# A change to a kernel

A Trainium2 kernel in raw Bass for eight cores. Each change is traced through the code before it is run; then its result is given, and at the end why.

## The inputs

From the reference program:

~~~python
kernel_name = 'mk_cond_seq_d1_seqx_r2_6d04ed'
~~~

The reference program's inputs, by name, type and shape, before any split over the cores:

~~~text
x: float32 [16, 512, 512]
cond_1024: float32 [16, 512]
L0_cond_ln1_w: float32 [512]
L0_cond_ln1_b: float32 [512]
L0_cond_ln2_w: float32 [512]
L0_cond_ln2_b: float32 [512]
L0_cond_wq: float32 [512, 512]
L0_cond_bq: float32 [512]
L0_cond_wk: float32 [512, 512]
L0_cond_bk: float32 [512]
L0_cond_wv: float32 [512, 512]
L0_cond_bv: float32 [512]
L0_cond_wo: float32 [512, 512]
L0_cond_bo: float32 [512]
L0_cond_wt_attn: float32 [512, 1024]
L0_cond_bt_attn: float32 [1024]
L0_cond_wt_ffn: float32 [512, 1024]
L0_cond_bt_ffn: float32 [1024]
L0_cond_w1: float32 [512, 2048]
L0_cond_b1: float32 [2048]
L0_cond_w2: float32 [2048, 512]
L0_cond_b2: float32 [512]
~~~

## The kernel

This version passes the check below. Parts that the changes do not touch are left out, as marked.

~~~python
from contextlib import ExitStack
import concourse.bass as bass
from concourse import mybir
ALU = mybir.AluOpType
ACT = mybir.ActivationFunctionType
AX = mybir.AxisListType
F32 = mybir.dt.float32
F32R = mybir.dt.float32r
P = 128
HI, LO = 0, 1
PASSES = [(HI, HI), (HI, LO), (LO, HI)]
Q_LO, Q_HI, K_HI, K_LO = range(4)
STACK_PARTS = [slice(Q_HI, K_HI + 1), slice(Q_LO, K_HI + 1, 2), slice(Q_HI, K_LO + 1, 2)]
EPS = 1e-5
DMA = 16
VECS = ("ln1_w", "ln1_b", "ln2_w", "ln2_b", "bq", "bk", "bv", "bt_attn", "bt_ffn", "b1")
def r(ap):
    return ap.bitcast(F32R)
def wait(eng, sem, value):
    if value > 0:
        eng.wait_ge(sem, value)
def conditioned_layer(nc, x, condT_in, vecs, wq, wk, wv, wo, bo, wt_attn, wt_ffn, w1, w2, b2, out):
    NB, T, D = x.shape
    KF = w1.shape[0]
    HD = 32
    NH = D // HD
    TT = T // P
    KD = D // P
    HG = P // HD
    NG = NH // HG
    RING = 8
    SUB = 4
    VW = 2 * HD + 1
    HALF = D // 2
# ... lines 35 to 43 left out
    def at(name, shape, offset):
        return nc.alloc_sbuf_tensor_at(name, shape, F32, offset=offset)
# ... lines 46 to 50 left out
    def sb(name, shape):
        n = 4
        for s in shape[1:]:
            n *= s
        return at(name, shape, take(n))
# ... lines 56 to 61 stand in the diff
    minus_half = sb("minus_half", [P, TT])
    stats = sb("stats", [P, TT, 6])
    mean_var = sb("mean_var", [P, TT, 2])
    neg_mean = sb("neg_mean", [P, TT])
    var_eps = sb("var_eps", [P, TT])
    rstd = sb("rstd", [P, TT])
    xz = sb("xz", [P, TT, D])
    xt = sb("xt", [P, T])
# ... lines 70 to 75 stand in the diff
    W_BYTES, FRING, RAW = 2 * KD * D * 4, 5, 4
    AHEAD = 3
    assert FRING == AHEAD + 2
    qkv_place = take(3 * W_BYTES)
    w_at = {n: at(f"w_{n}", [P, 2, KD, D], qkv_place + i * W_BYTES) for i, n in enumerate("kqv")}
    w_at["o"] = w_o
    w1_ring = at("w1_ring", [P, FRING, 2, KD, P], qkv_place)
    w2_ring = at("w2_ring", [P, FRING, 2, D], qkv_place + FRING * 2 * D * 4)
    raw = at("raw", [P, RAW, D], qkv_place + 2 * FRING * 2 * D * 4)
    assert 2 * FRING * 2 * D * 4 + RAW * D * 4 <= 3 * W_BYTES
    TILE = T * 4
    p_place, pf_place, halves_place, attnT_place = take(8 * TILE), take(4 * TILE), take(4 * TILE), take(8 * TILE)
    p_hi = at("p_hi", [P, 4, T], p_place)
    p_lo = at("p_lo", [P, 4, T], p_place + 4 * TILE)
    p_full = at("p_full", [P, 4, T], pf_place)
# ... lines 91 to 96 stand in the diff
    attnT = at("attnT", [P, 2, NG, T], attnT_place)
# ... lines 98 to 106 stand in the diff
    head_ones = sb("head_ones", [P, P])
# ... lines 108 to 113 stand in the diff
    zrows = staging
    lnT, fnT = [attnT, xnT], [xnT, attnT]
    hid, hid_full = p_hi, p_full
    with ExitStack() as whole:
        def sem(name):
            return whole.enter_context(nc.semaphore(name))
        st_pair, s_pair = (whole.enter_context(nc.psum_tensor(f"{name}_pair", [P, 2, 512], F32)) for name in ("st", "s"))
        ps = [pair[:, e, :] for pair in (st_pair, s_pair) for e in range(2)]
# ... lines 122 to 133 stand in the diff
        moments_done, rstd_done, z_done = sem("moments_done"), sem("rstd_done"), sem("z_done")
        x_turned, xt_copied, xn_hi, xn_lo = sem("x_turned"), sem("xt_copied"), sem("xn_hi"), sem("xn_lo")
        qk_ready, qk_hi, qk_lo = sem("qk_ready"), sem("qk_hi"), sem("qk_lo")
        stack_landed = [sem(f"stack_landed{i}") for i in range(RING)]
        v_ready, v_hi, v_lo = sem("v_ready"), sem("v_hi"), sem("v_lo")
        o_ready = sem("o_ready")
        s_ready, max_done = sem("s_ready"), sem("max_done")
        neg_turned, neg_copied = sem("neg_turned"), sem("neg_copied")
        neg_landed = [sem(f"neg_landed{i}") for i in range(2)]
        st_ready, exp_done, av_done = sem("st_ready"), sem("exp_done"), sem("av_done")
        split_dve, split_pool = sem("split_dve"), sem("split_pool")
        u_copied, halves_added, normed = sem("u_copied"), sem("halves_added"), sem("normed")
        halves_landed = [sem(f"halves_landed{i}") for i in range(2)]
        sum_landed = [sem(f"sum_landed{i}") for i in range(2)]
        recip_full, recip_hi, recip_done = sem("recip_full"), sem("recip_hi"), sem("recip_done")
        recip_row_landed, recip_spread = sem("recip_row_landed"), sem("recip_spread")
        head_ones_step = sem("head_ones_step")
        attn_hi, attn_lo = sem("attn_hi"), sem("attn_lo")
        resid_landed, resid_ready, res_done = sem("resid_landed"), sem("resid_ready"), sem("res_done")
        fstats_done, fmv_done, fmoments_done = sem("fstats_done"), sem("fmv_done"), sem("fmoments_done")
        frstd_done, fz_done, f_turned = sem("frstd_done"), sem("fz_done"), sem("f_turned")
        ft_copied, fn_hi, fn_lo, b2_added = sem("ft_copied"), sem("fn_hi"), sem("fn_lo"), sem("b2_added")
        fw_landed = [sem(f"fw_landed{i}") for i in range(RAW)]
# ... lines 157 to 164 stand in the diff
                 ("k", 0, 3, whole_slot(3)), ("q", 0, 3, whole_slot(4)), ("v", 0, 3, whole_slot(5)),
                 ("o", -1, 0, [24, 25, 27]), ("o", -1, 1, [28, 30, 31]), ("o", -1, 2, [33, 34, 36]),
                 ("o", -1, 3, [37, 38, 40]), ("k", 1, 0, whole_slot(9)), ("q", 1, 0, whole_slot(10)),
# ... lines 168 to 174 stand in the diff
                return SPREAD[i]
            return FIRST.get((kind, n), slots) if b == -1 else slots
# ... lines 177 to 183 stand in the diff
                return 18
            return unit_slots(b, i)[-1] + 1
        TURNS = sorted([(36 if t == 8 else SUB * t + 1, "neg", (t + 2) // NH, (t + 2) % NH // 2) for t in range(0, NH, 2)]
                       + [(23, "x", 1, 0), (27, "x", 1, 1), (30, "x", 1, 2), (34, "x", 1, 3)]
                       + [(50, "f", -1, 0), (51, "f", -1, 1), (53, "f", -1, 2), (54, "f", -1, 3)]
                       + [(32, "recip", 0, 0), (46, "recip", 0, 1), (62, "recip", 0, 2), (14, "recip", -1, 3)])
        ATTN_AT = [{37: (0, 0), 51: (0, 1)}, {3: (-1, 2), 18: (-1, 3), 47: (0, 0), 54: (0, 1)}]
# ... lines 191 to 202 stand in the diff
        FW_SPLIT_AT = {52: 0, 57: 2, 58: 1, 60: 3, 62: 4}
        FIRST_ORDER = [0, 2, 1, 3, 4, 5]
# ... lines 205 to 208 left out
        O_STEP = {4 + n: n for n in range(TT)}
        RES_STEP = {5 + n: n for n in range(TT)}
# ... lines 211 to 220 stand in the diff
        RESID_AT = {4: 0, 6: 1, 8: 2, 10: 3}
        MOMENTS2_AT, ROWS2_AT = 44, [47, 47, 48, 48]
        UNMAXED = NH * NB - 4
        def halves_for(bb, g):
# ... lines 225 to 230 stand in the diff
            return n % SUB in POOL_KT[n // 64]
        def tile_split(eng, n):
# ... lines 233 to 286 left out
        def out_projection(pe, bank, n, part):
            for m in range(4 * part, 4 * part + 4):
                g, j = m // 3, m % 3
                a, c = PASSES[j]
                last = pe.matmul(bank[:], r(attnT[:, a, g, n * P:(n + 1) * P]), r(w_o[:, c, g, :]),
# ... lines 292 to 301 left out
        with nc.Block() as block:
            @block.tensor
            def _(pe):
# ... lines 305 to 320 stand in the diff
                    if part == 0:
                        wait(pe, *bank_freed(b, i))
# ... lines 323 to 325 left out
                    if kind in "qk":
                        if kind == "k" and n == 0:
                            wait(pe, xn_lo, KD * bb + part + 1)
                        for j, (a, c) in enumerate(PASSES):
                            last = pe.matmul(bank[:], r(w_at[kind][:, a, part, n * P:(n + 1) * P]),
# ... lines 331 to 334 left out
                    elif kind == "v":
                        half, tile = n // 2, 2 * (n % 2) + part // 2
                        o = bank[:, (part // 2) * HALF:(part // 2 + 1) * HALF]
                        for k in (2 * (part % 2), 2 * (part % 2) + 1):
                            for j, (a, c) in enumerate(PASSES):
                                last = pe.matmul(o, r(lnT[bb][:, a, k, tile * P:(tile + 1) * P]),
                                                 r(w_at["v"][:, c, k, half * HALF:(half + 1) * HALF]),
                                                 start=(k == 0 and j == 0), stop=(k == KD - 1 and j == 2))
                        if part == 3:
                            last.then_inc(v_ready, 1)
                    else:
                        if n == 0 and part == 0:
                            wait(pe, attn_lo, NG * (bb + 1))
                        last = out_projection(pe, bank, n, part)
                        if part == 2:
                            last.then_inc(o_ready, 1)
                def attend(b, live, tau):
                    rel, h, kt = lagging(tau, 3)
                    if rel in live:
# ... lines 354 to 360 stand in the diff
                            if last_heads:
# ... lines 362 to 368 left out
                def up(i, parts=range(KD)):
# ... lines 370 to 377 left out
                    for k in parts:
                        if c == 0:
                            wait(pe, fn_lo, KD * b + k + 1)
                        for j, (a, d) in enumerate(PASSES):
                            last = pe.matmul(HB[i % 2][:], r(w1_ring[:, i % FRING, a, k, :]), r(fnT[b][:, d, k, :]),
# ... lines 383 to 389 left out
                def one_pass(b, live):
# ... lines 391 to 393 left out
                    for tau in range(64):
# ... lines 395 to 403 left out
                        if rel in live and tau % 2 == 0:
# ... lines 405 to 407 left out
                            for e in range(2):
                                pe.matmul(S[e][:], r(stack[0:96, 0, h % RING, (s + e) * P:(s + e + 1) * P]),
                                          r(stack[0:96, 1, h % RING, :]), start=True, stop=True).then_inc(s_ready, 1)
                        if s == 2:
                            attend(b, live, tau)
                        for i, (_, rel, _, _) in enumerate(UNITS):
                            for part, slot in enumerate(unit_slots(b, i)):
                                if slot == tau and rel in live:
                                    project(b, i, part)
                        for i, (when, kind, rel, n) in enumerate(TURNS):
                            if when != tau or rel not in live or (kind == "x" and b == -1):
                                continue
# ... lines 420 to 431 stand in the diff
                                bank = f_bank(n) if kind == "f" else TR
                                if bank is TR:
# ... lines 434 to 436 left out
                                    wait(pe, ft_copied, n - 1)
# ... lines 438 to 448 stand in the diff
                            up(*UP_AT[tau])
# ... lines 450 to 468 stand in the diff
                    wait(pe, hid_lo, i + 1)
# ... lines 470 to 474 left out
                    for q in range(TT):
                        if c == 0 and b:
                            wait(pe, acc_read, TT * (b - 1) + q + 1)
                        for j, (a, d) in enumerate(PASSES):
                            last = pe.matmul(ACC[q][:], r(hid[:, 2 * (i % 2) + a, q * P:(q + 1) * P]),
# ... lines 480 to 485 left out
                for i in range(STEPS + 1):
# ... lines 487 to 498 left out
                    if i in O_STEP:
# ... lines 500 to 504 left out
                        for part in range(3):
                            last = out_projection(pe, TB[n % 2], n, part)
                        last.then_inc(o_ready, 1)
                    if i in TURN_STEP:
# ... lines 509 to 513 left out
                        for q in range(TT):
                            last = pe.transpose(TB[f % 2][:, q * P:(q + 1) * P], zrows[:, q, f * P:(f + 1) * P], ident[:])
                        last.then_inc(f_turned, 1)
            @block.scalar
            def _(act):
                def round_weight(n, h):
                    hi, _, words = w_piece(n, h)
                    act.wait_ge(w_landed[n, h], DMA)
                    act.activation(r(hi), words, ACT.Copy).then_inc(w_hi_done, 1)
                def round_fw(j):
                    hi, _, words = fw_piece(j)
# ... lines 525 to 528 left out
                        downs(act, j // 2 - FRING + 1)
# ... lines 530 to 540 stand in the diff
                    if kind in "qk":
# ... lines 542 to 550 stand in the diff
                        wait(act, av_done, 64 * bb - 32 if n < 2 else 64 * bb)
                        k, h = 2 * (n % 2), 8 * (n // 2)
                        act.activation(r(v_op[:, k:k + 2, h:h + 8, 0:HD]),
                                       bank[:].rearrange("p (k h e) -> p k h e", k=2, h=8), ACT.Copy).then_inc(v_hi, 1)
                def copy_u(bb, h):
                    wait(act, av_done, 64 * bb + SUB * h + 4)
                    wait(act, halves_landed[h % 2], 2 * DMA * (8 * bb + h // 2))
                    wait(act, sum_landed[h % 2], DMA * (8 * bb + h // 2))
                    act.activation(u_sb[:, h % 2, :], u_bank(NH * bb + h)[0:VW, :], ACT.Copy).then_inc(u_copied, 1)
                def attention_hi(bb, g):
# ... lines 561 to 565 left out
                    act.activation(r(attnT[:, HI, g, :]), halves_for(bb, g)[:, 0, :], ACT.Identity,
                                   bias=vec[:, col["bv"] + g:col["bv"] + g + 1]).then_inc(attn_hi, 1)
                def modulate_second(b, f, bank):
                    wait(act, f_turned, KD * b + f + 1)
                    wait(act, st_ready, 64 * NB - 16)
                    act.activation(f_mod[:, f, :], bank[:], ACT.Identity, bias=mod[:, 1, 1, f, b:b + 1],
                                   scale=mod[:, 1, 0, f, b:b + 1]).then_inc(ft_copied, 1)
                def one_pass(b, live):
                    if b == 0:
                        act.wait_ge(w_lo_done, len(W_PIECES))
                    for tau in range(64):
                        t, s = tau // SUB, tau % SUB
                        for when, kind, rel, n in TURNS:
# ... lines 579 to 585 left out
                            elif kind == "x" and b >= 0:
                                wait(act, x_turned, KD * bb + n + 1)
                                wait(act, xn_lo, KD * bb + n)
                                act.activation(xt[:], TR[:], ACT.Identity, bias=mod[:, 0, 1, n, bb:bb + 1],
                                               scale=mod[:, 0, 0, n, bb:bb + 1]).then_inc(xt_copied, 1)
                        for when, kind, rel, f in TURNS:
                            if kind == "f" and when + F_LAG == tau and rel in live:
                                if f == 0:
                                    act.wait_ge(mod_done, 2)
                                modulate_second(b + rel, f, f_bank(f))
                        if 0 in live:
# ... lines 597 to 599 left out
                            act.activation(r(p_hi[:, tau % 4, :]), ST[tau % 2][:], ACT.Exp, scale=SCALE)
# ... lines 601 to 603 left out
                                copy_u(b + rel, h)
# ... lines 605 to 612 stand in the diff
                            if evacuated_at(b, i) == tau and rel in live and kind != "o":
# ... lines 614 to 617 left out
                def modulate_first(f):
# ... lines 619 to 629 stand in the diff
                modulate_first(2)
                modulate_first(3)
                passes(one_pass)
                for i in range(STEPS):
# ... lines 634 to 637 left out
                    if i < 2:
                        tile_split(act, 64 * NB - SUB + i)
                    act.activation(hid_full[:, i % 2, :], HB[i % 2][:], ACT.Gelu,
                                   bias=vec[:, col["b1"] + i % KF:col["b1"] + i % KF + 1]).then_inc(gelu_done, 1)
# ... lines 642 to 645 left out
                    if i + AHEAD < STEPS:
                        round_fw(2 * (i + AHEAD))
# ... lines 648 to 669 stand in the diff
                    dve.tensor_tensor(r(lo), words, hi, ALU.subtract).then_inc(fw_lo, 1)
                def split_first_fw(j):
                    hi, lo, words = fw_piece(j)
                    dve.wait_ge(fw_landed[j % RAW], DMA * (j // RAW + 1))
                    dve.tensor_copy(r(hi), words).then_inc(fw_hi_first, 1)
                    dve.wait_ge(fw_hi_first, FIRST_ORDER.index(j) + 1)
                    dve.tensor_tensor(r(lo), words, hi, ALU.subtract).then_inc(fw_lo_first, 1)
                def split_turned(hi_done, lo_done, to, b, f, tile):
                    dve.tensor_copy(r(to[:, HI, f, :]), tile[:]).then_inc(hi_done, 1)
                    wait(dve, hi_done, KD * b + f + 1)
                    dve.tensor_tensor(r(to[:, LO, f, :]), tile[:], to[:, HI, f, :], ALU.subtract).then_inc(lo_done, 1)
# ... lines 681 to 693 left out
                def evacuate(b, i):
                    kind, rel, n, _ = UNITS[i]
                    bank, bb = G[i % 2], b + rel
# ... lines 697 to 704 stand in the diff
                        dve.tensor_tensor(r(v_op[:, k:k + 2, h:h + 8, HD:2 * HD]),
                                          bank[:].rearrange("p (k h e) -> p k h e", k=2, h=8),
                                          v_op[:, k:k + 2, h:h + 8, 0:HD], ALU.subtract).then_inc(v_lo, 1)
                    else:
                        residual(bb, n, bank)
                def split_probabilities(b, live, tau):
                    rel, h, kt = lagging(tau, 1)
                    n = 64 * (b + rel) + SUB * h + kt
                    if rel in live and not splits_on_pool(n):
                        wait(dve, exp_done, n + 1)
                        dve.tensor_tensor(r(p_lo[:, kt, :]), p_full[:, kt, :], p_hi[:, kt, :],
                                          ALU.subtract).then_inc(split_dve, 1)
# ... lines 717 to 736 left out
                def one_pass(b, live):
                    for tau in range(64):
# ... lines 739 to 766 left out
                        for when, kind, rel, f in TURNS:
# ... lines 768 to 775 left out
                            elif kind == "f" and tau == when + F_LAG + 1:
# ... lines 777 to 780 left out
                                split_turned(fn_hi, fn_lo, fnT[bb], bb, f, f_mod[:, f, :])
# ... lines 782 to 785 left out
                            reciprocals(b + rel, g)
# ... lines 787 to 794 stand in the diff
                            if i == 0:
                                dve.wait_ge(frstd_done, 1)
                                for h in range(NH - HG, NH):
                                    wait(dve, stack_landed[h % RING], 3 * DMA * 2 * NB)
                            dve.tensor_scalar(zrows[:, i, :], res[0][:, i, :], neg_mean[:, i:i + 1], rstd[:, i:i + 1],
                                              ALU.add, ALU.mult).then_inc(fz_done, 1)
# ... lines 801 to 808 left out
                for i in range(TT):
# ... lines 810 to 819 stand in the diff
                        split_probabilities(NB, {-1}, 0)
                    if i in DONE_STEP:
                        b = DONE_STEP[i]
                        for q in range(TT):
                            wait(dve, acc_ready, TT * b + q + 1)
                            wait(dve, b2_added, TT * b + q + 1)
                            dve.tensor_tensor(res[b][:, q, :], ACC[q][:], res[b][:, q, :], ALU.add).then_inc(acc_read, 1)
# ... lines 827 to 858 left out
            def _(pool):
# ... lines 860 to 868 left out
                def normal_rows(i, rows_in, rows_out, z):
                    pool.tensor_scalar(rows_out[:, i, :], rows_in[:, i, :], neg_mean[:, i:i + 1], rstd[:, i:i + 1],
                                       ALU.add, ALU.mult).then_inc(z, 1)
                def second_rows(bb, i):
                    if i == 0:
                        for h in range(NH - HG, NH):
                            wait(pool, stack_landed[h % RING], 3 * DMA * 2 * NB)
                        wait(pool, f_turned, KD * bb)
                    normal_rows(i, res[bb], zrows, fz_done)
# ... lines 878 to 884 stand in the diff
                    pool.tensor_tensor(res[bb][:, i, :], res[bb][:, i, :], b2_b[:], ALU.add).then_inc(b2_added, 1)
                def split_probabilities(b, live, tau):
                    rel, h, kt = lagging(tau, 1)
                    n = 64 * (b + rel) + SUB * h + kt
                    if rel in live and splits_on_pool(n):
                        wait(pool, exp_done, n + 1)
                        pool.tensor_tensor(r(p_lo[:, kt, :]), p_full[:, kt, :], p_hi[:, kt, :],
                                           ALU.subtract).then_inc(split_pool, 1)
                def split_weight(n, h):
                    hi, lo, words = w_piece(n, h)
                    pool.wait_ge(w_hi_done, W_PIECES.index((n, h)) + 1)
                    pool.tensor_tensor(r(lo), words, hi, ALU.subtract).then_inc(w_lo_done, 1)
                def add_halves(bb, g):
                    for i in range(2):
# ... lines 899 to 904 stand in the diff
                                   pattern=[[-1, P]], channel_multiplier=1).then_inc(ident_done, 1)
                pool.memset(head_ones_raw[:], 0.0).then_inc(head_ones_step, 1)
                for part in range(2):
                    pool.wait_ge(head_ones_step, part + 1)
                    pool.affine_select(out=head_ones_raw[:], in_=head_ones_raw[:], compare_op=ALU.not_equal,
                                       fill=1.0, base=-ROW - HG * part, pattern=[[-1, HG], [0, HD]],
# ... lines 911 to 948 left out
            def _(sp):
                def heads_out(bb, h):
                    j, g = h % HG, h // HG
                    wait(sp, u_copied, NH * bb + h + 1)
                    wait(sp, recip_done, NG * bb + g)
                    sp.dma_start(sums[16 * j:16 * j + 16, :], u_sb[2 * HD:VW, h % 2, :]).then_inc(sum_landed[h % 2], DMA)
                    if j == 0 and (bb, g) == (NB - 1, 2):
                        wait(sp, qk_ready, 2 * KD * NB)
                        wait(sp, v_ready, 4 * NB)
                    elif j == 0:
                        wait(sp, attn_lo, NG * bb + g - 1)
# ... lines 960 to 969 stand in the diff
                    for part in range(2):
                        sp.dma_start(rows[ROW + HG * part:ROW + HG * (part + 1), 1, :],
                                     recips[:, 1 + part, :]).then_inc(recip_row_landed, DMA)
                def load_fw(j):
                    i, c = j // 2, j // 2 % KF
                    if j >= RAW:
                        fw_split(sp, j - RAW)
                    words = raw[:, j % RAW, :]
                    if j % 2 == 0:
                        sp.dma_start(words.rearrange("p (k n) -> p k n", k=KD), w1[c]).then_inc(fw_landed[j % RAW], DMA)
# ... lines 980 to 985 left out
                def one_pass(b, live):
                    for tau in range(64):
# ... lines 988 to 994 left out
                        for when, kind, rel, n in TURNS:
                            if kind == "neg" and when + 2 == tau and rel in live:
                                bb = b + rel
                                wait(sp, neg_copied, 8 * bb + n + 1)
                                h = 2 * n % RING
                                sp.dma_start(stack[96:97, 0, h:h + 2, :].rearrange("a h t -> a (h t)"), rows[ROW:ROW + 2 * TT, 0, n % 2 * P:(n % 2 + 1) * P]
                                             ).then_inc(neg_landed[n % 2], DMA)
                        for rel, h in STACK_AT[b].get(tau, ()):
                            if rel not in live:
                                continue
                            bb, g, j = b + rel, h // HG, h % HG
                            wait(sp, qk_lo, 2 * KD * bb + 2 * g + 2)
# ... lines 1007 to 1013 stand in the diff
                                heads_out(b + rel, h)
                        if tau - 1 in RECIP_AT and RECIP_AT[tau - 1][0] in live:
                            recip_rows(b + RECIP_AT[tau - 1][0], RECIP_AT[tau - 1][1])
                        if b == NB - 1 and tau in FW_LOAD_AT:
                            if FW_LOAD_AT[tau] == 0:
                                wait(sp, qk_ready, 2 * KD * NB)
                                wait(sp, v_ready, 4 * NB)
                            load_fw(FW_LOAD_AT[tau])
# ... lines 1022 to 1040 stand in the diff
                        load_fw(RAW + 3)
                        heads_out(NB - 1, NH - 2)
# ... lines 1043 to 1048 left out
                    if i == 4:
                        wait(sp, attn_lo, NG * NB)
                        sp.dma_start(res[1], x_v[1]).then_inc(resid_landed, DMA)
# ... lines 1052 to 1062 left out
def kernel(**inputs):
# ... lines 1064 to 1067 left out
    D = x.shape[2]
# ... lines 1069 to 1080 left out
    for core in range(CORES):
# ... lines 1082 to 1088 left out
~~~

## The check

Each version is built for the chip and then run in the instruction-level simulator with its race detector on. The run must end, and the outputs must be finite and agree with the reference within bounds. A version can fail by a data race, a semaphore race, a deadlock, NaN or inf, wrong values, a read of memory that it has not written, or a refusal by the build. The simulator fills memory that was never written with NaN and refuses most reads of bytes that still belong to an earlier tile.

## Change 1, to the kernel above

~~~diff
--- before.py
+++ after.py
@@ -56,6 +56,7 @@
     ident = sb("ident", [P, P])
     vec = sb("vec", [P, n_vec])
     condT = sb("condT", [P, KD, NB])
+    t_sum = sb("t_sum", [P, 2, 2, KD, NB])
     one_plus = sb("one_plus", [P, 2, KD, NB])
     shift_part = sb("shift_part", [P, 2, 2, KD, NB])
     mod = sb("mod", [P, 2, 2, KD, NB])
@@ -70,6 +71,7 @@
     xnT_place = take(2 * KD * T * 4)
     xnT = at("xnT", [P, 2, KD, T], xnT_place)
     staging = sb("staging", [P, 4, T])
+    ones_row = sb("ones_row", [1, P])
     bo_b = sb("bo_b", [P, D])
     b2_b = sb("b2_b", [P, D])
     w_o = sb("w_o", [P, 2, KD, D])
@@ -91,6 +93,7 @@
     u_place = take(2 * TILE)
     u_sb = at("u_sb", [VW, 2, T], u_place)
     rows = at("rows", [P, 2, T], u_place)
+    bias_rows = at("bias_rows", [1, 2, D], u_place)
     ROW = 96
     halves = at("halves", [P, 2, 2, T], halves_place)
     third_halves = at("third_halves", [P, 2, T], qkv_place + (FRING - 1) * 2 * D * 4)
@@ -98,9 +101,8 @@
     wt_raw = [[at(f"wt_raw_attn{h}", [P, KD, D], p_place + h * 4 * TILE) for h in range(2)],
               [at(f"wt_raw_ffn{h}", [P, KD, D], xnT_place + h * 4 * TILE) for h in range(2)]]
     w_raw = {"k": at("w_raw_k", [P, 2, KD, HALF], pf_place), "q": at("w_raw_q", [P, 2, KD, HALF], halves_place),
-             "v": at("w_raw_v", [P, 2, KD, HALF], p_place), "o": at("w_raw_o", [P, 2, KD, HALF], p_place + 4 * TILE)}
-    recip_b = sb("recip_b", [P, T])
-    t_rows = [[at(f"t_rows_attn{h}", [NB, D], attnT_place + h * TILE) for h in range(2)], [xt, recip_b]]
+             "v": at("w_raw_v", [P, 2, KD, HALF], xnT_place), "o": at("w_raw_o", [P, 2, KD, HALF], p_place + 4 * TILE)}
+    staging_second = at("staging_second", [P, 4, T], xnT_place + 4 * TILE)
     sums = sb("sums", [HG * 16, T // 16])
     recips = sb("recips", [HG * 16, 3, T // 16])
     head_ones_raw = sb("head_ones_raw", [P, P])
@@ -108,6 +110,7 @@
     neg_max = sb("neg_max", [P, 2, 2, TT])
     stack_place = take(2 * RING * T * 4)
     stack = at("stack", [P, 2, RING, T], stack_place)
+    xt_second = at("xt_second", [P, T], stack_place)
     f_mod = at("f_mod", [P, KD, T], stack_place)
     v_op = sb("v_op", [P, TT, NH, VW])
     res = [xz, halves[:].rearrange("p g c t -> p (g c) t")]
@@ -122,12 +125,13 @@
         ps += [whole.enter_context(nc.psum_tensor(f"ps{i}", [P, 512], F32)) for i in range(4, 8)]
         ST, S, G, TR, U = ps[0:2], ps[2:4], ps[4:6], ps[6], ps[7]
         ACC, HB, TB = ps[0:4], ps[4:6], ps[6:8]
-        vec_landed, cond_landed, bias_landed = sem("vec_landed"), sem("cond_landed"), sem("bias_landed")
+        vec_landed, cond_landed, bias_landed = sem("vec_landed"), sem("cond_landed"), [sem(f"bias_landed{i}") for i in range(2)]
+        row_ones_done, bias_spread, bias_copied = sem("row_ones_done"), sem("bias_spread"), sem("bias_copied")
         wt_landed = [[[sem(f"wt_landed{i}_{h}_{k}") for k in range(0, KD, 2)] for h in range(2)] for i in range(2)]
         w_landed = {(n, h): sem(f"w_landed_{n}{h}") for n in "kqvo" for h in range(2)}
         x0_landed = [sem(f"x0_landed{i}") for i in range(2)]
         ident_zero, ident_done, half_done, ones_done = sem("ident_zero"), sem("ident_done"), sem("half_done"), sem("ones_done")
-        t_ready, t_copied, t_turned = sem("t_ready"), sem("t_copied"), sem("t_turned")
+        t_ready, t_summed = sem("t_ready"), sem("t_summed")
         mod_step, mod_done = sem("mod_step"), sem("mod_done")
         w_hi_done, w_lo_done = sem("w_hi_done"), sem("w_lo_done")
         x_landed, stats_done, mv_done = sem("x_landed"), sem("stats_done"), sem("mv_done")
@@ -157,8 +161,8 @@
         fw_hi_first, fw_lo_first, fw_hi, fw_lo = sem("fw_hi_first"), sem("fw_lo_first"), sem("fw_hi"), sem("fw_lo")
         h_ready, gelu_done, hid_hi, hid_lo = sem("h_ready"), sem("gelu_done"), sem("hid_hi"), sem("hid_lo")
         down_done, acc_ready, acc_read, out_stored = sem("down_done"), sem("acc_ready"), sem("acc_read"), sem("out_stored")
-        W_PIECES = [("k", 0), ("q", 0), ("v", 0), ("k", 1), ("q", 1), ("v", 1), ("o", 0), ("o", 1)]
-        W_SPLIT_AT = {36: ("v", 0), 41: ("k", 1), 45: ("q", 1), 47: ("v", 1), 48: ("o", 0), 49: ("o", 1)}
+        W_PIECES = [("k", 0), ("q", 0), ("v", 0), ("k", 1), ("v", 1), ("q", 1), ("o", 0), ("o", 1)]
+        W_SPLIT_AT = {36: ("v", 0), 41: ("k", 1), 45: ("v", 1), 49: ("q", 1), 51: ("o", 0), 54: ("o", 1)}
         def whole_slot(t):
             return [SUB * t + s for s in range(SUB)]
         UNITS = [("k", 0, 2, whole_slot(0)), ("q", 0, 2, whole_slot(1)), ("v", 0, 2, whole_slot(2)),
@@ -168,7 +172,7 @@
                  ("v", 1, 0, whole_slot(11)), ("k", 1, 1, whole_slot(12)), ("q", 1, 1, whole_slot(13)),
                  ("v", 1, 1, [55, 57, 59, 60])]
         SPREAD = [[0, 1, 3, 4], [5, 6, 8, 9], [11, 12, 14, 15], [16, 17, 18, 19], [20, 22, 23, 24], [26, 28, 30, 31]]
-        FIRST = {("v", 0): [44, 44, 45, 45], ("k", 1): [46] * SUB, ("q", 1): [47] * SUB, ("v", 1): [56, 57, 59, 61]}
+        FIRST = {("v", 0): [44, 44, 45, 45], ("k", 1): [46] * SUB, ("q", 1): [47] * SUB, ("v", 1): [49, 50, 51, 52]}
         def unit_slots(b, i):
             kind, _, n, slots = UNITS[i]
             if b == 0 and i < len(SPREAD):
@@ -177,7 +181,7 @@
         def evacuated_at(b, i):
             kind, rel, n, _ = UNITS[i]
             if b == -1 and n == 1 and kind in "kq":
-                return 54 + (kind == "q")
+                return 47 + (kind == "q")
             if (kind, rel, n) == ("k", 1, 1):
                 return 53
             if (kind, rel, n) == ("k", 0, 3) and b:
@@ -191,12 +195,12 @@
         RECIP_AT = {23: (0, 0), 39: (0, 1), 55: (0, 2), 7: (-1, 3)}
         STACK_LATE = {45: [(1, 0)], 47: [(1, 1)], 48: [(1, 2)], 49: [(1, 3)], 57: [(1, 4)], 58: [(1, 5)], 60: [(1, 6)]}
         STACK_AT = {-1: {45: [(1, 0)], 47: [(1, 1)], 48: [(1, 2)], 49: [(1, 3)],
-                         56: [(1, 4)], 60: [(1, 5)], 61: [(1, 6)], 62: [(1, 7)]},
+                         52: [(1, 4)], 56: [(1, 5)], 60: [(1, 6)], 62: [(1, 7)]},
                     0: STACK_LATE | {12: [(0, 8)], 13: [(0, 9)], 14: [(0, 10)], 16: [(0, 11)],
                                      26: [(0, 12)], 27: [(0, 13)], 29: [(0, 14)], 32: [(0, 15)]},
                     1: {0: [(0, 7)], 10: [(0, 8)], 11: [(0, 9)], 13: [(0, 10)], 16: [(0, 11)],
                         26: [(0, 12)], 27: [(0, 13)], 29: [(0, 14)], 32: [(0, 15)]}}
-        WARM_UP = 15
+        WARM_UP = 28
         STEPS = NB * KF
         FIRST_PIECES = 2 * AHEAD
         FW_LOAD_AT = {40: 0, 41: 1, 42: 2, 43: 3, 53: 4, 60: 5, 61: 6}
@@ -211,10 +215,10 @@
         STATS_STEP = {6 + n: n for n in range(TT)}
         TURN_STEP = {10 + f: f for f in range(KD)}
         DONE_STEP = {KF + 1: 0, STEPS: 1}
-        CONDITION_AT = {slot: (1 - i // KD, i % KD) for i, slot in enumerate((49, 51, 52, 54, 55, 57, 58, 60))}
-        T_COPY_AT, T_TURN_AT, MODULATION_AT = {55: 1, 61: 0}, {62: 1, 63: 0}, 63
-        T_BANKS = [[ps[4], ps[5]], [ps[0], ps[1]]]
-        MOD_BANK = [[ps[7][:, 0:KD * NB], ps[6][:, 0:KD * NB]], [ps[7][:, h * KD * NB:(h + 1) * KD * NB] for h in range(2)]]
+        WT_LOAD_AT = {1: 1, 5: 0}
+        CONDITION_AT = {11: (1, [0]), 12: (1, [1]), 13: (1, [2]), 14: (1, [3]), 19: (0, [0, 1]), 20: (0, [2, 3])}
+        SCALE_AT, SHIFT_AT = 15, 21
+        MOD_BANK = [[ps[7], ps[6]], [ps[6], ps[6]]]
         POOL_KT = [(3,), (1, 3)]
         ADD_HALVES_AT = {27: (0, 0), 43: (0, 1), 59: (0, 2), 11: (-1, 3)}
         MOMENTS_AT, ROWS_AT = 15, {16: 0, 17: 1, 19: 2, 20: 3}
@@ -225,6 +229,8 @@
             return third_halves if (bb, g) == (NB - 1, 2) else halves[:, g % 2]
         def f_bank(f):
             return TR if f % 2 == 0 else G[1]
+        def staging_for(bb, g):
+            return staging_second if (bb, g) == (0, 1) else staging
         def u_bank(head):
             return S[0] if head >= UNMAXED and head % 2 == 0 else U
         def splits_on_pool(n):
@@ -305,16 +311,11 @@
                 def condition(i, h, k):
                     if k % 2 == 0:
                         pe.wait_ge(wt_landed[i][h][k // 2], DMA)
-                    last = pe.matmul(T_BANKS[i][h][0:NB, :], condT[:, k, :], wt_raw[i][h][:, k, :],
-                                     start=(k == 0), stop=(k == KD - 1))
+                    for f in range(KD):
+                        last = pe.matmul(MOD_BANK[i][h][:, (k * KD + f) * NB:(k * KD + f + 1) * NB],
+                                         wt_raw[i][h][:, k, f * P:(f + 1) * P], condT[:, k, :], start=True, stop=True)
                     if k == KD - 1:
                         last.then_inc(t_ready, 1)
-                def turn_condition(i, h):
-                    pe.wait_ge(t_copied, 2 * i + 2 - h)
-                    for k in range(KD):
-                        last = pe.transpose(MOD_BANK[i][h][:, k * NB:(k + 1) * NB], t_rows[i][h][0:NB, k * P:(k + 1) * P],
-                                            ident[0:NB, 0:NB])
-                    last.then_inc(t_turned, 1)
                 def project(b, i, part):
                     kind, rel, n, subs = UNITS[i]
                     bank, bb = G[i % 2], b + rel
@@ -354,7 +355,7 @@
                         n = 64 * (b + rel) + SUB * h + kt
                         tile_split(pe, n)
                         if n == 0:
-                            wait(pe, mod_done, 2)
+                            wait(pe, mod_done, 1)
                         if kt == 0:
                             last_heads = NH * (b + rel) + h >= UNMAXED
                             wait(pe, u_copied, NH * (b + rel) + h - last_heads)
@@ -420,12 +421,18 @@
                             if kind == "neg":
                                 wait(pe, max_done, 32 * (b + rel) + 4 * n + 4)
                                 wait(pe, *turn_bank_freed(b, i))
+                                if b == 0 and when > min(CONDITION_AT):
+                                    pe.wait_ge(t_summed, 3)
+                                if b == 0 and when > max(CONDITION_AT):
+                                    pe.wait_ge(t_summed, 4)
                                 pe.transpose(TR[0:2 * TT, 0:P], neg_max[:, n % 2].rearrange("p h q -> p (h q)"),
                                              ident[:]).then_inc(neg_turned, 1)
                             elif kind == "recip":
                                 wait(pe, *turn_bank_freed(b, i))
                                 spread_recips(b + rel, n)
                             else:
+                                if kind == "x" and b == 0 and n == 0:
+                                    pe.wait_ge(t_summed, 4)
                                 rows_done, rows_of, turned = ((z_done, xz, x_turned) if kind == "x"
                                                               else (fz_done, zrows, f_turned))
                                 wait(pe, rows_done, TT * (b + rel + 1))
@@ -438,11 +445,12 @@
                                 for q in range(TT):
                                     last = pe.transpose(bank[:, q * P:(q + 1) * P], rows_of[:, q, n * P:(n + 1) * P], ident[:])
                                 last.then_inc(turned, 1)
-                        if b == -1 and tau in CONDITION_AT:
-                            h, k = CONDITION_AT[tau]
-                            condition(1, h, k)
-                        if b == -1 and tau in T_TURN_AT:
-                            turn_condition(1, T_TURN_AT[tau])
+                        if b == 0 and tau in CONDITION_AT:
+                            h, ks = CONDITION_AT[tau]
+                            if ks[0] == 0:
+                                pe.wait_ge(neg_copied, 3 - h + (h == 0))
+                            for k in ks:
+                                condition(1, h, k)
                         if s != 2:
                             attend(b, live, tau)
                         if b == NB - 1 and tau in UP_AT:
@@ -450,19 +458,22 @@
                 pe.wait_ge(ident_done, 1)
                 for _ in range(WARM_UP):
                     pe.matmul(ps[7][:, 0:P], ident[:], ident[:], start=True, stop=True)
+                pe.wait_ge(row_ones_done, 1)
+                for i in range(2):
+                    pe.wait_ge(bias_landed[i], DMA)
+                    pe.matmul(ps[2 + i][:], ones_row[0:1, :], bias_rows[0:1, i, :], start=True, stop=True).then_inc(bias_spread, 1)
                 pe.wait_ge(cond_landed, DMA)
-                for h in (1, 0):
-                    for k in range(KD):
-                        condition(0, h, k)
-                        if (h, k) == (0, 0):
-                            turn_condition(0, 1)
+                for k in range(KD):
+                    condition(0, 1, k)
                 pe.wait_ge(z_done, TT)
                 for f in range(KD):
+                    if f >= 2:
+                        pe.wait_ge(bias_copied, f - 1)
                     for q in range(TT):
                         last = pe.transpose(ps[f][:, q * P:(q + 1) * P], xz[:, q, f * P:(f + 1) * P], ident[:])
                     last.then_inc(x_turned, 1)
-                    if f == 0:
-                        turn_condition(0, 0)
+                for k in range(KD):
+                    condition(0, 0, k)
                 passes(one_pass)
                 def down(i):
                     b, c = i // KF, i % KF
@@ -530,11 +541,6 @@
                     if j == 2 * (FRING - 1):
                         wait(act, attn_lo, NG + 3)
                     act.activation(r(hi), words, ACT.Copy).then_inc(fw_hi, 1)
-                def copy_condition(i, h):
-                    act.wait_ge(t_ready, 2 * i + 2 - h)
-                    if i:
-                        act.wait_ge(xn_lo, KD)
-                    act.activation(t_rows[i][h][0:NB, :], T_BANKS[i][h][0:NB, :], ACT.Copy).then_inc(t_copied, 1)
                 def evacuate(b, i):
                     kind, rel, n, _ = UNITS[i]
                     bank, bb = G[i % 2], b + rel
@@ -542,9 +548,12 @@
                         wait(act, qk_ready, unit_index(kind, bb, n) + 1)
                         if kind == "k":
                             for j in range(HG):
-                                wait(act, stack_landed[(n + 1) % 2 * HG + j], 3 * DMA * (2 * bb + (n + 1) // 2))
+                                if (bb, n) == (0, 2):
+                                    wait(act, stack_landed[j], 3 * DMA)
+                                if (bb, n) != (0, 1):
+                                    wait(act, stack_landed[(n + 1) % 2 * HG + j], 3 * DMA * (2 * bb + (n + 1) // 2))
                         part, bias = (K_HI, col["bk"]) if kind == "k" else (Q_HI, col["bq"])
-                        act.activation(r(staging[:, part, :]), bank[:], ACT.Identity,
+                        act.activation(r(staging_for(bb, n)[:, part, :]), bank[:], ACT.Identity,
                                        bias=vec[:, bias + n:bias + n + 1]).then_inc(qk_hi, 1)
                     elif kind == "v":
                         wait(act, v_ready, 4 * bb + n + 1)
@@ -605,8 +614,6 @@
                         if 0 in live:
                             act.activation(p_full[:, tau % 4, :], ST[tau % 2][:], ACT.Exp,
                                            scale=SCALE).then_inc(exp_done, 1)
-                        if b == -1 and tau in T_COPY_AT:
-                            copy_condition(1, T_COPY_AT[tau])
                         if b == -1 and tau in W_SPLIT_AT:
                             round_weight(*W_SPLIT_AT[tau])
                         for i, (kind, rel, _, _) in enumerate(UNITS):
@@ -619,11 +626,12 @@
                     act.wait_ge(x_turned, f + 1)
                     act.wait_ge(mod_done, 1)
                     wait(act, xn_lo, f - 1)
-                    act.activation((xt, recip_b)[f % 2][:], ps[f][:], ACT.Identity, bias=mod[:, 0, 1, f, 0:1],
+                    act.activation((xt, xt_second)[f % 2][:], ps[f][:], ACT.Identity, bias=mod[:, 0, 1, f, 0:1],
                                    scale=mod[:, 0, 0, f, 0:1]).then_inc(xt_copied, 1)
-                copy_condition(0, 1)
+                for i, bias_b in enumerate((bo_b, b2_b)):
+                    act.wait_ge(bias_spread, i + 1)
+                    act.activation(bias_b[:], ps[2 + i][:], ACT.Copy).then_inc(bias_copied, 1)
                 round_weight("k", 0)
-                copy_condition(0, 0)
                 round_weight("q", 0)
                 modulate_first(0)
                 modulate_first(1)
@@ -648,22 +656,29 @@
                         round_fw(2 * (i + AHEAD) + 1)
             @block.vector
             def _(dve):
-                def modulation(i):
+                def modulation(i, parts):
                     w, b, t = col["ln%d_w" % (i + 1)], col["ln%d_b" % (i + 1)], col[("bt_attn", "bt_ffn")[i]]
                     def over_batch(c):
                         return vec[:, c:c + KD].unsqueeze(2).broadcast_to([P, KD, NB])
-                    shift_ps, scale_ps = (part.rearrange("p (f b) -> p f b", f=KD) for part in MOD_BANK[i])
-                    dve.wait_ge(t_turned, 2 * i + 1 + i)
-                    dve.scalar_tensor_tensor(one_plus[:, i], scale_ps, 1.0, over_batch(t + KD), ALU.add, ALU.add
-                                             ).then_inc(mod_step, 1)
-                    dve.wait_ge(mod_step, 4 * i + 1)
-                    dve.tensor_tensor(mod[:, i, 0], one_plus[:, i], over_batch(w), ALU.mult).then_inc(mod_step, 1)
-                    dve.tensor_tensor(shift_part[:, i, 0], one_plus[:, i], over_batch(b), ALU.mult).then_inc(mod_step, 1)
-                    dve.wait_ge(mod_step, 4 * i + 3)
-                    dve.tensor_tensor(shift_part[:, i, 1], shift_part[:, i, 0], over_batch(t), ALU.add).then_inc(mod_step, 1)
-                    dve.wait_ge(mod_step, 4 * i + 4)
-                    dve.wait_ge(t_turned, 2 * i + 2)
-                    dve.tensor_tensor(mod[:, i, 1], shift_part[:, i, 1], shift_ps, ALU.add).then_inc(mod_done, 1)
+                    def summed(h):
+                        parts_of = MOD_BANK[i][h][:, 0:KD * KD * NB].rearrange("p (k f b) -> p f b k", k=KD, f=KD)
+                        dve.wait_ge(t_ready, 2 * i + 2 - h)
+                        dve.tensor_reduce(t_sum[:, i, h], parts_of, AX.X, ALU.add).then_inc(t_summed, 1)
+                        dve.wait_ge(t_summed, 2 * i + 2 - h)
+                        return t_sum[:, i, h]
+                    if "scale" in parts:
+                        scale_sum = summed(1)
+                        dve.scalar_tensor_tensor(one_plus[:, i], scale_sum, 1.0, over_batch(t + KD), ALU.add, ALU.add
+                                                 ).then_inc(mod_step, 1)
+                        dve.wait_ge(mod_step, 4 * i + 1)
+                        dve.tensor_tensor(mod[:, i, 0], one_plus[:, i], over_batch(w), ALU.mult).then_inc(mod_step, 1)
+                        dve.tensor_tensor(shift_part[:, i, 0], one_plus[:, i], over_batch(b), ALU.mult).then_inc(mod_step, 1)
+                        dve.wait_ge(mod_step, 4 * i + 3)
+                        dve.tensor_tensor(shift_part[:, i, 1], shift_part[:, i, 0], over_batch(t), ALU.add).then_inc(mod_step, 1)
+                    if "shift" in parts:
+                        shift_sum = summed(0)
+                        dve.wait_ge(mod_step, 4 * i + 4)
+                        dve.tensor_tensor(mod[:, i, 1], shift_part[:, i, 1], shift_sum, ALU.add).then_inc(mod_done, 1)
                 def split_fw(j):
                     hi, lo, words = fw_piece(j)
                     dve.wait_ge(fw_hi, j + 1 - FIRST_PIECES)
@@ -697,8 +712,9 @@
                     if kind in "qk":
                         wait(dve, qk_hi, unit_index(kind, bb, n) + 1)
                         hi, lo, bias = (K_HI, K_LO, col["bk"]) if kind == "k" else (Q_HI, Q_LO, col["bq"])
-                        dve.scalar_tensor_tensor(r(staging[:, lo, :]), bank[:], vec[:, bias + n:bias + n + 1],
-                                                 staging[:, hi, :], ALU.add, ALU.subtract).then_inc(qk_lo, 1)
+                        to = staging_for(bb, n)
+                        dve.scalar_tensor_tensor(r(to[:, lo, :]), bank[:], vec[:, bias + n:bias + n + 1],
+                                                 to[:, hi, :], ALU.add, ALU.subtract).then_inc(qk_lo, 1)
                     elif kind == "v":
                         wait(dve, v_hi, 4 * bb + n + 1)
                         k, h = 2 * (n % 2), 8 * (n // 2)
@@ -787,8 +803,10 @@
                         if b >= 0 and tau - 1 in ATTN_AT[b]:
                             rel, g = ATTN_AT[b][tau - 1]
                             attention_lo(b + rel, g)
-                        if b == -1 and tau == MODULATION_AT:
-                            modulation(1)
+                        if b == 0 and tau == SCALE_AT:
+                            modulation(1, ("scale",))
+                        if b == 0 and tau == SHIFT_AT:
+                            modulation(1, ("shift",))
                         for i, slot in enumerate(ROWS2_AT):
                             if b != NB - 1 or slot != tau:
                                 continue
@@ -810,10 +828,10 @@
                     dve.tensor_scalar(xz[:, i, :], xz[:, i, :], neg_mean[:, i:i + 1], rstd[:, i:i + 1],
                                       ALU.add, ALU.mult).then_inc(z_done, 1)
                 dve.wait_ge(vec_landed, DMA)
-                modulation(0)
+                modulation(0, ("scale", "shift"))
                 for f in range(KD):
                     dve.wait_ge(xt_copied, f + 1)
-                    split_turned(xn_hi, xn_lo, lnT[0], 0, f, (xt, recip_b)[f % 2])
+                    split_turned(xn_hi, xn_lo, lnT[0], 0, f, (xt, xt_second)[f % 2])
                 passes(one_pass)
                 for i in range(STEPS + 1):
                     if i == 0:
@@ -878,7 +896,7 @@
                 def residual_bias(bb, i):
                     if i == 0:
                         pool.wait_ge(resid_landed, DMA * (bb + 1))
-                        pool.wait_ge(bias_landed, 2 * DMA)
+                        pool.wait_ge(bias_copied, 2)
                     pool.tensor_tensor(res[bb][:, i, :], res[bb][:, i, :], bo_b[:], ALU.add).then_inc(resid_ready, 1)
                 def add_b2(bb, i):
                     wait(pool, fz_done, TT * bb + i + 1)
@@ -899,6 +917,7 @@
                         wait(pool, halves_landed[i], 2 * DMA * (8 * bb + 2 * g + 2))
                     a = halves_for(bb, g)[:, 0, :]
                     pool.tensor_tensor(a, a, halves_for(bb, g)[:, 1, :], ALU.add).then_inc(halves_added, 1)
+                pool.memset(ones_row[:], 1.0).then_inc(row_ones_done, 1)
                 pool.memset(ident[:], 0.0).then_inc(ident_zero, 1)
                 pool.wait_ge(ident_zero, 1)
                 pool.affine_select(out=ident[:], in_=ident[:], compare_op=ALU.not_equal, fill=1.0, base=0,
@@ -960,10 +979,11 @@
                     for c in range(2):
                         sp.dma_start(halves_for(bb, g)[HD * j:HD * (j + 1), c, :],
                                      u_sb[HD * c:HD * (c + 1), h % 2, :]).then_inc(halves_landed[h % 2], DMA)
-                def load_condition(i, weight):
-                    for h in (1, 0):
-                        for k in range(0, KD, 2):
-                            sp.dma_start(wt_raw[i][h][:, k:k + 2], weight[h, :, k:k + 2]).then_inc(wt_landed[i][h][k // 2], DMA)
+                def load_condition(i, weight, h):
+                    for k in range(0, KD, 2):
+                        sp.dma_start(wt_raw[i][h][:, k:k + 2], weight[h, :, k:k + 2]).then_inc(wt_landed[i][h][k // 2], DMA)
+                def load_weight(n, h):
+                    sp.dma_start(w_raw[n][:, h], W_IN[n][h]).then_inc(w_landed[n, h], DMA)
                 def recip_rows(bb, g):
                     wait(sp, recip_done, NG * bb + g + 1)
                     wait(sp, recip_spread, NG * bb + g)
@@ -1007,7 +1027,14 @@
                             wait(sp, st_ready, 64 * bb + SUB * (h - RING) + 4)
                             for i, parts in enumerate(STACK_PARTS):
                                 sp.dma_start(stack[HD * i:HD * (i + 1), :, h % RING, :],
-                                             staging[HD * j:HD * (j + 1), parts, :]).then_inc(stack_landed[h % RING], DMA)
+                                             staging_for(bb, g)[HD * j:HD * (j + 1), parts, :]).then_inc(stack_landed[h % RING], DMA)
+                        if b == 0 and tau in WT_LOAD_AT:
+                            if WT_LOAD_AT[tau]:
+                                wait(sp, w_lo_done, W_PIECES.index(("v", 1)) + 1)
+                            else:
+                                for h in range(HG, 2 * HG):
+                                    wait(sp, stack_landed[h], 3 * DMA)
+                            load_condition(1, wt_ffn, WT_LOAD_AT[tau])
                         if s == 0:
                             rel, h = (0, t - 2) if t >= 2 else (-1, t + NH - 2)
                             if rel in live:
@@ -1022,19 +1049,18 @@
                 sp.dma_start(condT[:], condT_in).then_inc(cond_landed, DMA)
                 for i in range(2):
                     sp.dma_start(xz[:, 2 * i:2 * i + 2, :], x_v[0, :, 2 * i:2 * i + 2, :]).then_inc(x0_landed[i], DMA)
-                load_condition(0, wt_attn)
+                W_IN = {"k": wk, "q": wq, "v": wv, "o": wo}
+                load_condition(0, wt_attn, 1)
+                for i, bias in enumerate((bo, b2)):
+                    sp.dma_start(bias_rows[0:1, i, :], bias.rearrange("(a d) -> a d", a=1)).then_inc(bias_landed[i], DMA)
+                load_weight("k", 0)
+                load_weight("q", 0)
                 sp.dma_start(vec[:], vecs).then_inc(vec_landed, DMA)
-                W_IN = {"k": wk, "q": wq, "v": wv, "o": wo}
-                for n, h in (("k", 0), ("q", 0), ("k", 1), ("q", 1)):
-                    sp.dma_start(w_raw[n][:, h], W_IN[n][h]).then_inc(w_landed[n, h], DMA)
-                sp.wait_ge(t_ready, 2)
-                for n, h in W_PIECES:
-                    if n in "kq":
-                        continue
-                    sp.dma_start(w_raw[n][:, h], W_IN[n][h]).then_inc(w_landed[n, h], DMA)
-                sp.dma_start(bo_b[:], bo.rearrange("(a d) -> a d", a=1).partition_broadcast(P)).then_inc(bias_landed, DMA)
-                sp.dma_start(b2_b[:], b2.rearrange("(a d) -> a d", a=1).partition_broadcast(P)).then_inc(bias_landed, DMA)
-                load_condition(1, wt_ffn)
+                load_condition(0, wt_attn, 0)
+                for n, h in W_PIECES[2:]:
+                    if n == "o" and h == 0:
+                        sp.wait_ge(t_ready, 1)
+                    load_weight(n, h)
                 passes(one_pass)
                 for i in range(STEPS):
                     if i == 0:
~~~

### Trace

1. Diff in order.
- Buffers added: t_sum, ones_row, and bias_rows in u_place.
- w_raw_v moves from p_place to xnT_place. staging_second is at xnT_place + 4·TILE. recip_b and t_rows go. xt_second is at stack_place.
- Semaphores: bias_landed becomes a pair, row_ones_done, bias_spread, bias_copied and t_summed are new, and t_copied/t_turned go.
- Schedules: W_PIECES, W_SPLIT_AT, FIRST, evacuated_at, STACK_AT[-1], WARM_UP. WT_LOAD_AT, SCALE_AT and SHIFT_AT are new, and CONDITION_AT changes. MOD_BANK becomes ps[7]/ps[6] for layer 0 and ps[6] twice for layer 1.
- PE: condition writes [P, 2] columns per (k, f). The second layer's conditioning moves to b = 0 behind neg_copied. Turns wait on t_summed. Bias rows are spread by a matmul.
- ACT: copy_condition goes, biases are copied, k evacuation waits differ, staging_for is used.
- DVE: tensor_reduce sums, then modulation in two parts.
- Pool: memset of ones_row. residual_bias waits bias_copied.
- SP: load order, and wt_ffn loaded at b = 0, tau 1 and 5.

2. Sizes. The banks are 512 wide and x_v uses TT = 4 tiles, so T = D = 512, KD = 4, TILE = 2048 bytes, HALF = 256. xnT is 16384 bytes, 8 TILE. w_raw_v is 2·4·256·4 = 8192 bytes and covers xnT bytes 0 to 8191. staging_second is 4·512·4 = 8192 bytes and covers 8192 to 16383. They are disjoint. wt_raw_ffn0 covers 0 to 8191 (w_raw_v's bytes), and wt_raw_ffn1 covers 8192 to 16383 (staging_second's bytes). Growth is a few hundred bytes plus 512·4 for ones_row, less 2048 for recip_b, so no total is formed.

3. Bias path. Does anything read bo_b before its write? SP loads bias_rows, PE waits bias_landed[i] and row_ones_done, and ACT copies after bias_spread. residual_bias waits bias_copied 2. Transposes into ps[2] and ps[3] wait bias_copied 1 and 2. The K = 1 matmul has matching one-partition operands. u_place is first reused by copy_u on ACT, long after ACT's bias_spread wait. Closed.

4. Layer 0 conditioning. Column (k·4+f)·2 + b ends at 31, and each matmul has start=True over its own columns. A later start clears bits, not data, and nothing accumulates, so the partials stay. The rearrange "p (k f b) -> p f b k" reduces over k, which matches. t_ready 1 is met by h=1 and 2 by h=0, and t_summed gives 1 then 2. The shift bank ps[7] differs from the DVE-read ps[6]. PE runs the warm-up in ps[7] before it, in order. U's first use waits mod_done 1. No fault here.

5. Setup loads. "o",0 goes over wt_raw_attn1 at p_place + 4·TILE: SP waits t_ready 1, met by h=1's last matmul. v no longer touches p_place, where wt_raw_attn0 sits. xt_second lies on stack slot 0. Its reader is DVE's split_turned, earlier in DVE order than the qk_lo that gates each stack DMA. Good.

6. Layer 1 semaphore values: t_ready 3 and 4, t_summed 3 and 4, mod_step 5, 7, 8, then mod_done 2. ACT waits mod_done 2 before the f modulations. Turns after tau 20 wait t_summed 4. The turn at tau 17 waits t_summed 3, produced by DVE at tau 15. No cycle shows there.

7. WT_LOAD_AT = {1: 1, 5: 0}. Trip tau 1: the value is 1, so SP does `wait(sp, w_lo_done, W_PIECES.index(("v", 1)) + 1)`, which is w_lo_done ≥ 5, and then load_condition(1, wt_ffn, 1) writes wt_raw_ffn1, bytes 8192 to 16383. Those belong to staging_second, not to w_raw_v. Trip tau 5: SP waits stack_landed[4..7] ≥ 48 and writes bytes 0 to 8191. The waits look exchanged. Does another line order tau 1 behind the readers of staging_second?

8. The last readers are SP's stack DMAs for heads 4 to 7 (g = 1, bb = 0), issued at b = -1, tau 52, 56, 60 and 62. After tau 62, printed SP code up to b = 0, tau 1 holds no stack_landed wait. STACK_AT[0] starts at tau 12, the next neg DMA is at tau 3, and heads_out for rel -1 at b = 0 would need batch -1. The neg DMA at tau 59 waits neg_copied 1 only, before head 7's DMAs are issued. w_lo_done comes from Pool's weight splits and observes no stack DMA. ACT's wait on stack_landed[4..7] is in the evacuation of k(0,2), at b = 0 and on another engine. SP lines 988 to 994 are not printed.

9. Does sharing SP's queue order them? The Trainium skill's DMA page (Bandwidth & Descriptors) says completion is not FIFO per issuing engine and nothing orders DMAs across the 16 engines. The only order is the completion semaphore. So head 7's read of staging_second and the wt_ffn write of the same bytes are unordered: a write-after-read race.

10. CONDITION_AT on PE. Both layer 1 parts write ps[6], which is TR. neg turns use TR[0:8, 0:128] at b = -1 tau 57, then b = 0 tau 1, 9, 17, 25. Before tau 11 three have been turned. The wait is `neg_copied, 3 - h + (h == 0)`: for h = 1 it is 2, for h = 0 it is 4. At tau 19 four have been turned, so 4 is exact. At tau 11 the third copy is not covered.

11. Can another PE wait cover the tau 9 copy by tau 11? attend at tau 10 lags by 3 and asks for split and exp of n = 7; the one at tau 11 comes after the condition. The ST-bank wait lines are not printed; by bank parity they would need exp 9 at most. sp's neg DMA is at tau 11, and the stack row it writes is consumed later. No printed line orders them. The condition matmuls write columns 0 to 7 of TR while the copy may still read them, in the same bank and partitions. This is a second unordered pair, and for a PSUM bank.

12. q(0,1) and k(0,1) evacuate to staging_second at tau 47 and 48. No earlier reader of those bytes exists, so the absent ring wait is harmless. For k(0,2) the added wait on slots 0 to 3 protects staging from the g = 0 DMAs.

13. Weighing. The waits present all have producers, so a hang is not expected, and values would mostly survive in real timing. Two pairs lack an order: the wt_ffn load over staging_second at b = 0 tau 1 (met first), and the condition matmul over the third neg transpose at tau 11. The forecast is that the race detector reports a data race.

Verdict before the run: it fails with a data race (chance of passing: 8 in 100).

### Result

The version failed with a data race.

~~~text
RaceCondition: Single-core race (core 0)
WRITE(wt_raw_ffn1_82) without proper synchronization with prior op READ(staging_second_87) that updates stack_landed4 to 16, but this WRITE only waited on stack_landed4 >= 0. Both are SDMA packets (numbered per (queue, engine) ring, over the whole run, in the order their producers registered them): prior is packets on HWDGE queue of SP (qSPDynamicHW) engines 0,1,2,3,4,5,6,7,8,9,10,11,12,13,14,15 (#30 on engine 0); current is packets on HWDGE queue of SP (qSPDynamicHW) engines 0,1,2,3,4,5,6,7,8,9,10,11,12,13,14,15 (#44 on engine 0): the two DMAs spray these bytes over their engines differently  [cut]
Prior Instruction I-5128 :  SP DMACopy out=[dt.float32@stack_93_set+2048:[[8192, 32], [4096, 2], [1, 512]]] in=[dt.float32@staging_second_87_set+512:[[2048, 32], [512, 2], [1, 512]]] queue=qSPDynamicHW mode=Copy oob_is_err=True cce_op=AluOpType.bypass single_packet=False ant_dge_precooked=False  update:S[stack_landed4]+=16
Current Instruction I-5148 :  SP DMACopy out=[dt.float32@wt_raw_ffn1_82_set:[[2048, 128], [1, 1024]]] in=[dt.float32@wt_ffn_set+262144:[[2048, 128], [1, 1024]]] queue=qSPDynamicHW mode=Copy oob_is_err=True cce_op=AluOpType.bypass single_packet=False ant_dge_precooked=True  update:S[wt_landed1_1_0]+=16
~~~

## Trying a fix

Steps 7 to 9 found this. I-5148 is the `wt_raw_ffn1` load, I-5128 a head 4 stack DMA reading `staging_second`. The write observed `stack_landed4` >= 0, but needs the reads landed. The two WT_LOAD_AT arms must exchange waits. The `neg_copied` wait of steps 10 and 11 must count 3.

~~~diff
--- before.py
+++ after.py
@@ -449,5 +449,5 @@
                             h, ks = CONDITION_AT[tau]
                             if ks[0] == 0:
-                                pe.wait_ge(neg_copied, 3 - h + (h == 0))
+                                pe.wait_ge(neg_copied, 4 - h)
                             for k in ks:
                                 condition(1, h, k)
@@ -1030,5 +1030,5 @@
                                              staging_for(bb, g)[HD * j:HD * (j + 1), parts, :]).then_inc(stack_landed[h % RING], DMA)
                         if b == 0 and tau in WT_LOAD_AT:
-                            if WT_LOAD_AT[tau]:
+                            if not WT_LOAD_AT[tau]:
                                 wait(sp, w_lo_done, W_PIECES.index(("v", 1)) + 1)
                             else:
~~~

At tau 1 SP waits for 48 on slots 4 to 7, from DMAs it issued by tau 62 of the pass before, so no cycle arises. At tau 5 `w_lo_done` >= 5 covers both halves of `w_raw_v`. PE waits for 3 copies at tau 11 and 4 at tau 19, each turned earlier; the copy likely runs on ACT at tau 10, so no hang is expected. The remaining risk is a fault in left-out lines that the first one hid. Chance of passing: 83 in 100.

The patched version passed the check.

The run confirms that both edits together build, finish and match the reference, but not on a chip, where the patched version was not run. The exchanged test cures the fault. It places the wait for head 7's DMAs at tau 1, where the change had it at tau 5. Exchanging the two places in `wt_raw` would keep the early load free of them. The `neg_copied` edit is not proven alone; the copy at tau 10 is a guess.

## Why change 1 failed

The deciding rule is from the Trainium skill's DMA page: one queue does not order completions, and only the full semaphore count says that a DMA has finished. Within one ring a later write does follow an earlier read, but these two DMAs spread the bytes over the engines differently. By that page a chip could be harmed too, likeliest at head 7, issued last; this was not run. Before the change `staging_second` did not exist and the stack copies read `staging`, outside `xnT`.

The trace in hindsight. The forecast was right, and steps 7 to 9 decided it. The message confirms their pair at head 4, while the trace stressed head 7.

Step 12 is false if read in order: "q(0,1) and k(0,1) evacuate to staging_second at tau 47 and 48"; `47 + (kind == "q")` gives k 47, q 48.

Step 2 is false on `ones_row`: `sb` multiplies 4 bytes by `shape[1:]`, so `[1, P]` takes 128·4 = 512 bytes per partition, not 512·4. With 128 bytes for `t_sum` and 2048 fewer for `recip_b`, these buffers shrink the total.

Step 3 is loose: `rows` also lies at `u_place`, and SP reads its neg rows at b = -1, tau 59, before any `copy_u`. Those rows start at partition 96 and `bias_rows` is on partition 0, so the conclusion stands.

Step 8 left unprinted SP lines open; the result settles them. Step 9 goes too far in "The only order is the completion semaphore": within one ring a later write follows an earlier read. Its conclusion stands, because these DMAs put the same bytes on different engines. Step 11 rested on unprinted bank waits and an unprinted `lagging`.

Step 10's recount holds: turns at tau 57, 1 and 9 make three, while the wait is 2. In the patched version `4 - h` gives 3 and 4. It is a likely second fault; no run shows it alone.

To carry over. When a load is split into pieces that overlay different retired buffers, compute each piece's byte range and match it to the wait in front of that piece. DMAs issued earlier by the same engine do not count as finished readers until a wait covers them, unless each shared byte is read and then written through the same ring.
